# A change to a kernel

A Trainium2 kernel in Tile for eight cores. Each change is traced through the code before it is run; then its result is given, and at the end why.

## The inputs

From the reference program:

~~~python
kernel_name = 'mk_adj_ffn_d2_adj_r2_a0d0bd'
~~~

The reference program's inputs, by name, type and shape, before any split over the cores:

~~~text
x: bfloat16 [5000, 128]
adj: bfloat16 [5000, 5000]
L0_gnn_h0: bfloat16 [5000, 128]
L0_gnn_y: bfloat16 [5000, 16]
L0_ffn_Wr: bfloat16 [128, 8]
L0_ffn_W1s: bfloat16 [128, 512]
L0_ffn_b1s: bfloat16 [512]
L0_ffn_W2s: bfloat16 [512, 128]
L0_ffn_b2s: bfloat16 [128]
L0_ffn_W1p: bfloat16 [8, 128, 512]
L0_ffn_b1p: bfloat16 [8, 512]
L0_ffn_W2p: bfloat16 [8, 512, 128]
L0_ffn_b2p: bfloat16 [8, 128]
L1_gnn_weight: bfloat16 [257, 128]
L1_gnn_bias: bfloat16 [128]
L1_ffn_gate_w: bfloat16 [128, 8]
L1_ffn_gate_b: bfloat16 [8]
L1_ffn_W1: bfloat16 [8, 128, 256]
L1_ffn_b1: bfloat16 [8, 256]
L1_ffn_W2: bfloat16 [8, 256, 128]
L1_ffn_b2: bfloat16 [8, 128]
~~~

## The kernel

This version passes the check below.

~~~python
import concourse.bass as bass
from concourse import mybir
from concourse.masks import make_identity
ACT = mybir.ActivationFunctionType
ALU = mybir.AluOpType
AX = mybir.AxisListType
BF = mybir.dt.bfloat16
F32 = mybir.dt.float32
U32 = mybir.dt.uint32
HF = mybir.dt.float16
P = 125
T = 5
R = 8
NT = P * T
D = 128
FS = 512
H1 = 256
E = 8
WC = FS + FS // R + H1
GROUPS = ((0, 3), (3, 5))
ON_ACT = (1, 3)
def input_shard_spec():
    X = ("core_a", "core_b", "hbm")
    return {
        "x": (X, None),
        "L0_gnn_h0": (X, None),
        "L0_ffn_W1s": (None, X),
        "L0_ffn_b1s": (X,),
        "L0_ffn_W1p": (X, None, None),
        "L0_ffn_b1p": (X, None),
        "L1_ffn_W1": (X, None, None),
        "L1_ffn_b1": (X, None),
    }
def kernel(tc, ins, outs):
    nc = tc.nc
    out = outs[0]
    adj = ins["adj"]
    y = ins["L0_gnn_y"]
    C = y.shape[1]
    PS = bass.MemoryType.PSUM
    with tc.tile_pool(name="c", bufs=1) as cp, \
         tc.tile_pool(name="w", bufs=2) as wp, \
         tc.tile_pool(name="ps", bufs=2, space=PS) as pp:
        def sb(shape, dt, name, tag=None):
            return cp.tile(shape, dt, name=name, tag=tag or name)
        def psA(shape, dt, name):
            return pp.tile(shape, dt, name=name, tag="A")
        def psM(shape, dt, name):
            return pp.tile(shape, dt, name=name, tag="M", bufs=3)
        def psD(shape, dt, name):
            return pp.tile(shape, dt, name=name, tag="DG", bufs=1)
        NOSYNC = mybir.DependencyInfo(mybir.DependencyClass.NoSync, mybir.DependencyReason.DATA)
        SYNC = mybir.DependencyInfo(mybir.DependencyClass.Sync, mybir.DependencyReason.DATA)
        pe = [None]
        def mm(*a, **k):
            pe[0] = nc.tensor.matmul(*a, **k)
            return pe[0]
        def tr(*a, **k):
            pe[0] = nc.tensor.transpose(*a, **k)
            return pe[0]
        def after(inst, first, info=NOSYNC):
            tc.add_manual_dep(inst.ins, first.ins.name, info, reason="issue order")
        xj = sb([P, T, D], BF, "xj")
        nc.sync.dma_start(out=xj[:], in_=ins["x"].rearrange("(t p) d -> p t d", t=T))
        yl = sb([P, R * T, C], BF, "yl")
        yv = y.rearrange("(k p) c -> p k c", p=P)
        nc.sync.dma_start(out=yl[:, :16], in_=yv[:, :16])
        pid = nc.sync.partition_id()
        row0 = nc.sync.snap(pid * NT)
        ylo = sb([P, T, C], BF, "ylo")
        for ta, tb in GROUPS:
            nc.sync.dma_start(out=ylo[:, ta:tb], in_=y[bass.ds(row0 + ta * P, (tb - ta) * P), :]
                              .rearrange("(p t) c -> p t c", t=tb - ta))
        def load_rows(gi, r):
            ta, tb = GROUPS[gi]
            rc = wp.tile([P, 3, NT], BF, name="rc", tag="rc", bufs=8)
            d = nc.sync.dma_start(out=rc[:, :tb - ta], in_=adj[bass.ds(row0 + ta * P, (tb - ta) * P), r * NT:(r + 1) * NT]
                                  .rearrange("(p t) j -> p t j", t=tb - ta))
            return rc, d
        lead = [max(0, 256 - (tb - ta) * P) for ta, tb in GROUPS]
        def load_cols(gi, r):
            ta, tb = GROUPS[gi]
            n = (tb - ta) * P + lead[gi]
            bc = wp.tile([P, 3, NT], BF, name="bc", tag="rc", bufs=8)
            bc = bc.rearrange("p a b -> p (a b)")[:, :T * n].rearrange("p (t i) -> p t i", t=T)
            lo = ta * P - lead[gi]
            d = nc.sync.dma_start(out=bc, in_=adj[r * NT:(r + 1) * NT, bass.ds(row0 + lo, n)]
                                  .rearrange("(t p) i -> p t i", t=T))
            return bc, d
        queue = [("r", g, r) for g in range(len(GROUPS)) for r in range(R)] + [("c", g, r) for g in range(len(GROUPS)) for r in range(R)]
        big = {}
        def pump(upto):
            while queue and len(big) < upto:
                q = queue.pop(0)
                big[q] = load_rows(*q[1:]) if q[0] == "r" else load_cols(*q[1:])
        pump(2)
        ident = sb([128, 128], BF, "ident")
        make_identity(nc, ident[:])
        ident16 = sb([128, 128], HF, "ident16")
        nc.vector.tensor_copy(ident16[:], ident[:])
        ident32 = sb([128, 128], F32, "ident32")
        nc.vector.tensor_copy(ident32[:], ident[:])
        rowsel = sb([128, 8], F32, "rowsel")
        nc.vector.tensor_reduce(rowsel[:], ident.rearrange("p (s c) -> p s c", c=16), AX.X, ALU.add)
        zero = sb([128, 512], BF, "zero")
        nc.gpsimd.memset(zero[:], 0.0)
        onec = sb([P, 128], BF, "onec")
        nc.vector.memset(onec[:], 1.0)
        cen = sb([128, 128], BF, "cen")
        nc.vector.tensor_scalar(cen[:], ident[:], -1.0 / D, None, ALU.add)
        onesr = sb([1, 128], BF, "onesr")
        nc.vector.memset(onesr[:], 1.0 / D)
        phalf = sb([P, T], F32, "phalf")
        nc.gpsimd.memset(phalf[:], -0.5)
        gel = sb([1, P], BF, "gel")
        nc.scalar.activation(gel[:], onec[:1, :P], ACT.Gelu)
        iota8 = sb([P, E], F32, "iota8")
        nc.gpsimd.iota(iota8[:], pattern=[[1, E]], base=0, channel_multiplier=0,
                       allow_small_or_imprecise_dtypes=True)
        def ln_stats(src, k, nm):
            st = wp.tile([P, T, 6], F32, name="st" + nm, tag="st")
            mv = wp.tile([P, T, 2], F32, name="mv" + nm, tag="mv")
            for t in range(k):
                nc.vector.bn_stats(st[:, t, :], src[:, t, :])
                nc.vector.bn_aggr(mv[:, t, :], st[:, t, :])
            rs = wp.tile([P, T, 1], F32, name="rs" + nm, tag="rs")
            ve = wp.tile([P, T], F32, name="ve" + nm, tag="ve")
            nc.vector.tensor_scalar(ve[:, :k], mv[:, :k, 1], 1e-5, None, ALU.add)
            nc.gpsimd.tensor_tensor(rs[:, :k, 0], ve[:, :k], phalf[:, :k], ALU.pow)
            return mv, rs
        XA = D + 1
        xa0 = sb([P, T, XA], HF, "xa0")
        nc.gpsimd.memset(xa0[:, :, D:XA], 1.0)
        mv, rs = ln_stats(xj, T, "0")
        for t in range(T):
            xa_last = nc.vector.tensor_scalar(xa0[:, t, :D], xj[:, t, :], mv[:, t, 0:1], rs[:, t, 0:1],
                                    ALU.subtract, ALU.mult)
        warm = psM([128, 512], F32, "warm")
        for i in range(14):
            mm(warm[:, :512], zero[:, :128], zero[:], start=True, stop=True)
        xall = sb([P, R, T * XA], HF, "xall", tag="xall")
        with tc.collective(replica_groups=[list(range(R))], shared_outs=[xall[:]], sems=1) as cc:
            (sx,) = cc.sems
            nx = cc.remote_dma_broadcast_einops(xall[:], xa0.rearrange("p t d -> p (t d)"), remote_sem=sx,
                                                repeat="R p f -> S p R f")
            cc.wait_inc(sx, nx, acquire=[xall[:]])
        ypo = sb([P, T, 8, C], BF, "ypo")
        nc.vector.tensor_copy(ypo[:], ylo[:].unsqueeze(2).to_broadcast([P, T, 8, C]))
        yps = psA([128, T, P + 3], BF, "yps")
        for q in range(T):
            tr(yps[:, q, :P], ypo[:, q].rearrange("p a c -> p (a c)"), ident[:P, :P])
        yTo = sb([128, NT], BF, "yTo")
        nc.vector.tensor_copy(yTo.rearrange("c (t p) -> c t p", t=T), yps[:, :, :P])
        yr = sb([128, 8, NT], BF, "yr")
        def make_yr(gi):
            a, b = GROUPS[gi][0] * P, GROUPS[gi][1] * P
            for s8 in range(8):
                nc.vector.tensor_scalar(yr[:, s8, a:b], yTo[:, a:b], rowsel[:, s8:s8 + 1], None, ALU.mult)
        make_yr(0)
        yT = sb([128, T, P], BF, "yT")
        def make_yT(a, b):
            yps = psA([128, T, P + 3], BF, "yps")
            for q in range(a, b):
                tr(yps[:, q, :P], yl.rearrange("p k c -> p (k c)")[:, q * 128:(q + 1) * 128],
                                    ident[:P, :P])
            nc.scalar.activation(yT[:, a:b], yps[:, a:b, :P], ACT.Copy)
        make_yT(0, 2)
        wown = sb([128, WC], HF, "wown")
        wr32 = sb([128, 2 * E], F32, "wr32")
        wall = sb([128, R, WC], HF, "wall")
        wsh = sb([128, 4, R, FS // R // 4], HF, "wsh")
        wshf = wsh.rearrange("d c r f -> d (c r f)")
        def prepare_w1():
            for lo, hi, parts in ((0, FS, ((0, FS, 4),)), (FS, WC, ((FS, FS + 64, 4), (FS + 64, WC, 2)))):
                wps = psM([128, 512], F32, "wps")
                mm(wps[:, :hi - lo], cen[:], wq[:, lo:hi], start=True, stop=False)
                mm(wps[:, :hi - lo], onesr[:], bq[:, lo:hi], start=False, stop=True)
                for a, b, c in parts:
                    nc.scalar.activation(wown[:, a:b].rearrange("d (c f) -> d c f", c=c),
                                         wps[:, a - lo:b - lo].rearrange("d (f c) -> d c f", c=c), ACT.Copy)
            with tc.collective(replica_groups=[list(range(R))], shared_outs=[wall[:]], sems=1) as cc:
                (sw,) = cc.sems
                nw = cc.remote_dma_broadcast_einops(wall[:], wown[:], remote_sem=sw, repeat="R p f -> S p R f")
                cc.wait_inc(sw, nw, acquire=[wall[:]])
            nc.gpsimd.tensor_copy(wsh[:], wall[:, :, FS:FS + 64].rearrange("d r (c f) -> d c r f", c=4))
        w2p = sb([128, E, 4, D], BF, "w2p")
        w2s = sb([128, 4, D], BF, "w2s")
        b2 = sb([128, D], BF, "b2")
        nc.gpsimd.memset(b2[:], 0.0)
        v2 = sb([128, E, 2, D], BF, "v2")
        b2b = sb([128, D], BF, "b2b")
        nc.gpsimd.memset(b2b[:], 0.0)
        b2h = sb([128, D], HF, "b2h")
        gw = sb([128, 2, D], BF, "gw")
        gwe = sb([P, D], BF, "gwe")
        gb = sb([P, D], BF, "gb")
        xo = sb([P, T, D], BF, "xo")
        h0 = sb([P, T, D], BF, "h0")
        x1 = sb([P, T, D], F32, "x1")
        def load_w2():
            for ta, tb in GROUPS:
                for dst, src in ((xo, "x"), (h0, "L0_gnn_h0")):
                    nc.sync.dma_start(out=dst[:, ta:tb], in_=ins[src][ta * P:tb * P, :]
                                      .rearrange("(p t) d -> p t d", t=tb - ta))
            nc.sync.dma_start(out=w2p[:], in_=ins["L0_ffn_W2p"].rearrange("e (f c) d -> f e c d", c=4))
            nc.sync.dma_start(out=w2s[:], in_=ins["L0_ffn_W2s"].rearrange("(f c) d -> f c d", c=4))
            nc.sync.dma_start(out=b2b[:E, :], in_=ins["L1_ffn_b2"][:, :])
            nc.sync.dma_start(out=b2[:E, :], in_=ins["L0_ffn_b2p"][:, :])
            nc.sync.dma_start(out=b2[E:E + 1, :], in_=ins["L0_ffn_b2s"].rearrange("(o f) -> o f", o=1))
        def late(a):
            for inst in (nc.vector.tensor_copy(wr32[:], wr[:]),
                         nc.vector.tensor_copy(b2h[:], b2b[:]),
                         nc.vector.scalar_tensor_tensor(x1[:], h0[:], 0.1, xo[:], ALU.mult, ALU.add)):
                after(inst, am_inst[0])
        am_inst = [None]
        def load_w3():
            nc.sync.dma_start(out=gw[:], in_=ins["L1_gnn_weight"][0:256, :].rearrange("(a d) o -> d a o", a=2))
            nc.sync.dma_start(out=gwe[:], in_=ins["L1_gnn_weight"][256:257, :].partition_broadcast(P))
            nc.sync.dma_start(out=gb[:], in_=ins["L1_gnn_bias"].rearrange("(o f) -> o f", o=1).partition_broadcast(P))
            nc.sync.dma_start(out=v2[:], in_=ins["L1_ffn_W2"].rearrange("e (f c) d -> f e c d", c=2))
        fillers = []
        def fill(ns):
            while ns > 0 and fillers:
                try:
                    ns -= next(fillers[0])
                except StopIteration:
                    fillers.pop(0)
        def run(gen):
            for gap in gen:
                fill(gap)
        def bank(gi, name):
            tl = pp.tile([P, 512], F32, name=name, tag="S%d" % gi, bufs=1)
            mm(tl[:], zero[:, :P], zero[:], start=True, stop=False, skip_group_check=True)
            return tl
        def load_w1(gate):
            after(nc.sync.dma_start(out=wq[:, :FS], in_=ins["L0_ffn_W1p"][0]), gate, SYNC)
            nc.sync.dma_start(out=wq[:, FS:FS + 64], in_=ins["L0_ffn_W1s"][:, :])
            nc.sync.dma_start(out=wq[:, FS + 64:], in_=ins["L1_ffn_W1"][0])
            nc.sync.dma_start(out=bq[:, :FS], in_=ins["L0_ffn_b1p"][:, :])
            nc.sync.dma_start(out=bq[:, FS:FS + 64], in_=ins["L0_ffn_b1s"].rearrange("(o f) -> o f", o=1))
            nc.sync.dma_start(out=bq[:, FS + 64:], in_=ins["L1_ffn_b1"][:, :])
            nc.sync.dma_start(out=wr[:, :E], in_=ins["L0_ffn_Wr"][:, :])
            nc.sync.dma_start(out=wr[:, E:], in_=ins["L1_ffn_gate_w"][:, :])
            nc.sync.dma_start(out=br[:], in_=ins["L1_ffn_gate_b"].rearrange("(o f) -> o f", o=1).partition_broadcast(P))
        pump(3)
        d = nc.sync.dma_start(out=yl[:, 16:], in_=yv[:, 16:])
        after(d, xa_last, SYNC)
        wq = sb([128, WC], BF, "wq")
        bq = sb([1, WC], BF, "bq")
        wr = sb([128, 2 * E], BF, "wr")
        br = sb([P, E], BF, "br")
        load_w1(xa_last)
        pump(6)
        for i in (3, 4, 5):
            after(big[("r", 0, i)][1], xa_last, SYNC)
        at = sb([P, R * T, NT], BF, "at")
        Sb = {}
        def phase1(gi, hooks):
            ta, tb = GROUPS[gi]
            k = tb - ta
            n = k * P
            kk = 512 // n
            S = Sb[gi] = bank(gi, "S%d" % gi)
            pend = []
            last = [None]
            def drain(keep):
                while len(pend) > keep:
                    js, am = pend.pop(0)
                    for a, j in enumerate(js):
                        for t in range(k):
                            last[0] = mm(S[:, t * XA:(t + 1) * XA], am[:, a * n + t * P:a * n + (t + 1) * P],
                                             xall[:, j // T, (j % T) * XA:(j % T + 1) * XA],
                                             start=False, stop=(j == R * T - 1), skip_group_check=True)
            for i, j0 in enumerate(range(0, R * T, kk)):
                js = list(range(j0, min(j0 + kk, R * T)))
                if j0 in hooks:
                    hooks[j0]()
                pump(gi * R + j0 // T + 6)
                aps = psA([P, kk * k, P + 3], BF, "aps")
                for a, j in enumerate(js):
                    rc = big[("r", gi, j // T)][0]
                    u = j % T
                    for t in range(k):
                        ti = tr(aps[:, a * k + t, :P], rc[:, t, u * P:(u + 1) * P], ident[:P, :P])
                        if last[0] is not None:
                            after(ti, last[0])
                mps = psM([P, 512], F32, "mps")
                for a, j in enumerate(js):
                    mm(mps[:, a * n:(a + 1) * n], yT[:, j // 8, :], yr[:, j % 8, ta * P:tb * P],
                                     start=True, stop=True, skip_group_check=True)
                m = len(js)
                dst = at[:, j0:j0 + m, ta * P:tb * P]
                nc.scalar.activation(dst.rearrange("j a (t p) -> j a t p", p=P),
                                     aps[:, :m * k, :P].rearrange("j (a t) p -> j a t p", t=k), ACT.Copy)
                am = wp.tile([P, 512], BF, name="am", tag="am", bufs=10)
                am_inst[0] = nc.vector.tensor_tensor(am[:, :m * n].rearrange("j (a i) -> j a i", i=n),
                                        mps[:, :m * n].rearrange("j (a i) -> j a i", i=n), dst, ALU.mult)
                pend.append((js, am))
                drain(2 if gi or i >= 12 else 7)
                yield m * k * 200
            drain(0)
            yield 100
        def normed_T(src, k, nm):
            mv, rs = ln_stats(src, k, nm)
            xs = wp.tile([P, 3, D], F32, name="xs" + nm, tag="xs")
            for t in range(k):
                nc.vector.tensor_scalar(xs[:, t, :], src[:, t, :], mv[:, t, 0:1], rs[:, t, 0:1],
                                        ALU.subtract, ALU.mult)
            yield 5000
            tp = psA([128, 512], F32, "tp" + nm)
            for t in range(k):
                tr(tp[:, t * P:(t + 1) * P], xs[:, t, :], ident32[:P, :P])
            n = k * P
            xT = wp.tile([128, 3 * P], HF, name="xT" + nm, tag="xT", bufs=2)
            nc.scalar.activation(xT[:, :n], tp[:, :n], ACT.Copy, bias=1.0)
            xT32 = wp.tile([128, 3 * P], F32, name="xT32" + nm, tag="xT32", bufs=2)
            nc.vector.tensor_copy(xT32[:, :n], tp[:, :n])
            yield 700
            return xT, xT32
        gbf = sb([P, T, 128], HF, "gbf")
        nc.gpsimd.memset(gbf[:], 0.0)
        nc.gpsimd.memset(gbf[:, :, E:E + 1], 1.0)
        def route(xT, k, layer, nm):
            lps = (psD if layer else psA)([P, T, E], F32, "lps" + nm)
            for t in range(k):
                mm(lps[:, t, :], xT[:, t * P:(t + 1) * P], wr32[:, layer * E:(layer + 1) * E],
                                 start=True, stop=True)
            lg = wp.tile([P, T, E], F32, name="lg" + nm, tag="lg")
            if layer == 0:
                nc.vector.tensor_copy(lg[:, :k, :], lps[:, :k, :])
            else:
                nc.vector.tensor_tensor(lg[:, :k, :], lps[:, :k, :], br[:].unsqueeze(1).to_broadcast([P, k, E]), ALU.add)
            mx = wp.tile([P, T, 8], F32, name="mx" + nm, tag="mx")
            ix = wp.tile([P, T, 8], U32, name="ix" + nm, tag="ix")
            w = wp.tile([P, T, 3], F32, name="w" + nm, tag="w")
            ex = wp.tile([P, T, E], F32, name="ex" + nm, tag="ex")
            for t in range(k):
                nc.vector.max(mx[:, t, :], lg[:, t, :])
            if layer == 0:
                nc.vector.tensor_tensor(w[:, :k, 2], mx[:, :k, 0], mx[:, :k, 1], ALU.subtract)
                nc.scalar.activation(w[:, :k, 2], w[:, :k, 2], ACT.Tanh, scale=0.5)
            else:
                nc.vector.tensor_tensor(ex[:, :k, :], lg[:, :k, :], mx[:, :k, 0:1].to_broadcast([P, k, E]), ALU.subtract)
                nc.scalar.activation(ex[:, :k, :], ex[:, :k, :], ACT.Tanh, scale=0.5)
            for t in range(k):
                nc.vector.max_index(ix[:, t, :], mx[:, t, :], lg[:, t, :])
            g = wp.tile([P, T, E], F32, name="g" + nm, tag="g")
            o2 = wp.tile([P, T, E], F32, name="o2" + nm, tag="o2")
            io = iota8[:].unsqueeze(1).to_broadcast([P, k, E])
            nc.vector.tensor_tensor(g[:, :k, :], io, ix[:, :k, 0:1].to_broadcast([P, k, E]), ALU.is_equal)
            nc.vector.tensor_tensor(o2[:, :k, :], io, ix[:, :k, 1:2].to_broadcast([P, k, E]), ALU.is_equal)
            if layer == 0:
                nc.vector.tensor_scalar(w[:, :k, 0], w[:, :k, 2], 0.5, 0.5, ALU.mult, ALU.add)
                nc.vector.tensor_scalar(w[:, :k, 1], w[:, :k, 2], -0.5, 0.5, ALU.mult, ALU.add)
                nc.vector.tensor_tensor(g[:, :k, :], g[:, :k, :], w[:, :k, 0:1].to_broadcast([P, k, E]), ALU.mult)
                nc.vector.tensor_tensor(o2[:, :k, :], o2[:, :k, :], w[:, :k, 1:2].to_broadcast([P, k, E]), ALU.mult)
                nc.vector.tensor_tensor(g[:, :k, :], g[:, :k, :], o2[:, :k, :], ALU.add)
            else:
                nc.vector.tensor_tensor(g[:, :k, :], g[:, :k, :], o2[:, :k, :], ALU.add)
                nc.vector.tensor_scalar(lg[:, :k, :], ex[:, :k, :], -1.0, 1.0, ALU.mult, ALU.add)
                nc.vector.reciprocal(lg[:, :k, :], lg[:, :k, :])
                nc.vector.scalar_tensor_tensor(ex[:, :k, :], ex[:, :k, :], 1.0, lg[:, :k, :], ALU.add, ALU.mult)
                nc.vector.tensor_reduce(w[:, :k, 0], ex[:, :k, :], AX.X, ALU.add)
                nc.vector.tensor_tensor(g[:, :k, :], g[:, :k, :], ex[:, :k, :], ALU.mult)
                nc.vector.reciprocal(w[:, :k, 1], w[:, :k, 0])
                nc.vector.tensor_tensor(g[:, :k, :], g[:, :k, :], w[:, :k, 1:2].to_broadcast([P, k, E]), ALU.mult)
            return g
        def gates_T(g, ta, tb, nm):
            k = tb - ta
            nc.vector.tensor_copy(gbf[:, ta:tb, :E], g[:, :k, :])
            gps = psA([128, T, P + 3], HF, "gps" + nm)
            for t in range(k):
                tr(gps[:, t, :P], gbf[:, ta + t, :], ident16[:P, :P])
            gT = wp.tile([128, T * P], HF, name="gT" + nm, tag="gT", bufs=2)
            nc.vector.tensor_copy(gT[:, :k * P].rearrange("p (t i) -> p t i", i=P), gps[:, :k, :P])
            return gT
        def first(lhs, xT, n, nm):
            per = 512 // n
            h = wp.tile([128, 4 * 375], HF, name="h" + nm, tag="h", bufs=4)
            for i in range(0, 4, per):
                hp = psM([128, 512], F32, "hp" + nm)
                for c in range(per):
                    mm(hp[:, c * n:(c + 1) * n], lhs[i + c], xT[:, :n],
                                     start=True, stop=True, skip_group_check=True)
                nc.scalar.activation(h[:, i * n:(i + per) * n], hp[:, :per * n], ACT.Gelu)
            return h
        def feed0(xT, xT32, ta, k, nm, src, acc, gap):
            n = k * P
            units = [(0, wall[:, 0, :FS], w2p[:, 0]), (-1, wshf, w2s)]
            units += [(e, wall[:, e, :FS], w2p[:, e]) for e in range(1, E)]
            units = [(e, [w[:, c * 128:(c + 1) * 128] for c in range(4)], w2) for e, w, w2 in units]
            hs = [first(units[0][1], xT, n, nm)]
            g = route(xT32, k, 0, nm)
            base = src
            for i, (e, _, w2) in enumerate(units):
                if i + 1 < len(units):
                    hs.append(first(units[i + 1][1], xT, n, nm))
                yield gap
                h = hs.pop(0)
                if i == 1:
                    gT = gates_T(g, ta, ta + k, nm)
                yps = psA([P, 4, D], F32, "yps" + nm)
                for t in range(k):
                    for c in range(4):
                        mm(yps[:, t, :], h[:, c * n + t * P:c * n + (t + 1) * P], w2[:, c, :],
                                         start=(c == 0), stop=(c == 3 and e >= 0))
                    if e < 0:
                        mm(yps[:, t, :], gT[:, t * P:(t + 1) * P], b2[:], start=False, stop=True)
                if e < 0:
                    nc.vector.tensor_tensor(acc, yps[:, :k, :], base, ALU.add)
                else:
                    for t in range(k):
                        nc.vector.scalar_tensor_tensor(acc[:, t, :], yps[:, t, :], g[:, t, e:e + 1],
                                                       base[:, t, :], ALU.mult, ALU.add)
                base = acc
        zall = sb([P, R, T * D], HF, "zall")
        g2 = [zall[:, :, a * D:b * D] for a, b in GROUPS]
        x2 = sb([P, T, D], F32, "x2")
        x2n = sb([P, T, D], HF, "x2n")
        rl = sb([P, T, 2], F32, "rl")
        xqs = {}
        def stage2(gi, cc, gap):
            ta, tb = GROUPS[gi]
            k = tb - ta
            n = k * P
            nm = "a%d" % gi
            sv = Sb[gi][:, :k * XA].rearrange("p (t d) -> p t d", d=XA)
            nc.vector.tensor_scalar(rl[:, ta:tb, 0:1], sv[:, :, D:XA], 1e-12, None, ALU.max)
            nc.vector.reciprocal(rl[:, ta:tb, 1], rl[:, ta:tb, 0])
            nc.vector.tensor_scalar(rl[:, ta:tb, 1], rl[:, ta:tb, 1], 0.9, None, ALU.mult)
            for t in range(k):
                nc.vector.scalar_tensor_tensor(x1[:, ta + t, :], sv[:, t, :D], rl[:, ta + t, 1:2], x1[:, ta + t, :],
                                               ALU.mult, ALU.add)
            xT, xT32 = yield from normed_T(x1[:, ta:tb], k, nm)
            acc = x2[:, ta:tb]
            yield from feed0(xT, xT32, ta, k, nm, x1[:, ta:tb], acc, gap)
            mv, rs = ln_stats(acc, k, "b%d" % gi)
            for t in range(k):
                nc.vector.tensor_scalar(x2n[:, ta + t, :], acc[:, t, :], mv[:, t, 0:1], rs[:, t, 0:1],
                                        ALU.subtract, ALU.mult)
            yield 4000
            tp = psA([128, 4, 128], HF, "tq%d" % gi)
            for t in range(k):
                tr(tp[:, t, :P], x2n[:, ta + t, :], ident16[:P, :P])
            xj2 = sb([128, n], HF, "xj%d" % gi)
            nc.vector.tensor_copy(xj2.rearrange("d (p t) -> d t p", t=k), tp[:, :k, :P])
            xq = sb([128, k, P], HF, "xq%d" % gi)
            nc.scalar.activation(xq[:], tp[:, :k, :P], ACT.Copy)
            yield 700
            zp = psA([P, 4, D], F32, "zp%d" % gi)
            for t in range(k):
                mm(zp[:, t, :], xj2[:, t * P:(t + 1) * P], gw[:, 1, :], start=True, stop=True)
            z = sb([P, k, D], HF, "z%d" % gi)
            nc.scalar.activation(z[:], zp[:, :k, :], ACT.Copy)
            ni = cc.remote_dma_broadcast_einops(g2[gi], z.rearrange("p t d -> p (t d)"),
                                                remote_sem=cc.sems[gi], repeat="R p f -> S p R f")
            cc.wait_inc(cc.sems[gi], ni, acquire=[g2[gi]])
            xqs[gi] = xq
        ne = sb([P, T], F32, "ne")
        sel32 = sb([128, 32], F32, "sel32")
        nc.vector.tensor_reduce(sel32[:], ident.rearrange("p (c b) -> p b c", b=32), AX.X, ALU.add)
        def diagonal(gi):
            ta, tb = GROUPS[gi]
            k = tb - ta
            DG = pp.tile([128, 3, 32], F32, name="DG%d" % gi, tag="DG", bufs=1)
            step = 2 * T
            for j0 in range(0, R * T, step):
                pump((2 + gi) * R + j0 // T + 7)
                prev = pe[0]
                with tc.high_priority():
                    for j in range(j0, j0 + step):
                        bc = big[("c", gi, j // T)][0]
                        bv = bc[:, j % T, lead[gi]:].rearrange("j (p t) -> j t p", t=k)
                        for t in range(k):
                            for c in range(4):
                                a, b = 32 * c, min(32 * c + 32, P)
                                ci = mm(DG[a:b, t, :b - a], at[:, j, (ta + t) * P + a:(ta + t) * P + b], bv[:, t, a:b],
                                        start=(j == 0 and t == 0), stop=(j == R * T - 1), tile_position=(0, a),
                                        skip_group_check=True)
                                after(ci, prev)
                                prev = ci
                yield step * k * 25 + 220
            dgm = wp.tile([P, 3, 32], F32, name="dgm", bufs=1)
            nc.vector.memset(dgm[96:], 0.0)
            for a, b in ((0, 96), (96, P)):
                w = min(32, b - a)
                nc.vector.tensor_tensor(dgm[a:b, :k, :w], DG[a:b, :k, :w],
                                        sel32[a:b, :w].unsqueeze(1).to_broadcast([b - a, k, w]), ALU.mult)
            nc.vector.tensor_reduce(ne[:, ta:tb], dgm[:, :k, :], AX.X, ALU.add)
        Ob = {}
        pe_last = [None]
        def open_O(gi):
            ta, tb = GROUPS[gi]
            O = Ob[gi] = bank(gi, "O%d" % gi)
            for t in range(tb - ta):
                mm(O[:, t * D:(t + 1) * D], xqs[gi][:, t, :], gw[:, 0, :], start=False, stop=False,
                                 skip_group_check=True)
        def neighbours(gz, gi):
            za, zb = GROUPS[gz]
            ta, tb = GROUPS[gi]
            O = Ob[gi]
            for r in range(R):
                for v in range(za, zb):
                    for t in range(tb - ta):
                        pe_last[0] = mm(O[:, t * D:(t + 1) * D], at[:, r * T + v, (ta + t) * P:(ta + t + 1) * P],
                                         g2[gz][:, r, (v - za) * D:(v - za + 1) * D],
                                         start=False, stop=(gz == len(GROUPS) - 1 and r == R - 1 and v == zb - 1),
                                         skip_group_check=True)
                    yield (tb - ta) * 66
        def residual2(gi):
            ta, tb = GROUPS[gi]
            k = tb - ta
            nc.vector.tensor_tensor(x2[:, ta:tb], x2[:, ta:tb], gb[:].unsqueeze(1).to_broadcast([P, k, D]), ALU.add)
            for t in range(ta, tb):
                nc.vector.scalar_tensor_tensor(x2[:, t, :], gwe[:], ne[:, t:t + 1], x2[:, t, :], ALU.mult, ALU.add)
                mm(Ob[gi][:, (t - ta) * D:(t - ta + 1) * D], ident32[:P, :P], x2[:, t, :],
                                 start=False, stop=False, skip_group_check=True)
        oall = sb([P, R, T * D], BF, "oall", tag="xall")
        og = [oall[:, :, a * D:b * D] for a, b in GROUPS]
        x4 = sb([P, T, D], BF, "x4")
        def keep_warm(m):
            wt = psM([128, 512], F32, "wt")
            for _ in range(m):
                after(mm(wt[:], zero[:, :128], zero[:], start=True, stop=True), pe_last[0])
        def transposed(xs, k, xT, xT32, nm):
            n = k * P
            tp = psA([128, 512], F32, "tp" + nm)
            for t in range(k):
                pe_last[0] = tr(tp[:, t * P:(t + 1) * P], xs[:, t, :], ident32[:P, :P])
            nc.vector.tensor_copy(xT32, tp[:, :n])
            nc.scalar.activation(xT, tp[:, :n], ACT.Copy, bias=1.0)
        def stage4(cc):
            Os = [Ob[gi][:, :(b - a) * D].rearrange("p (t d) -> p t d", d=D) for gi, (a, b) in enumerate(GROUPS)]
            xT = sb([128, NT], HF, "xTd", tag="xj")
            xT32 = sb([128, NT], F32, "xT32d", tag="x1")
            acc = sb([P, T, D], F32, "acc", tag="x2")
            st = [ln_stats(Os[gi], b - a, "d%d" % gi) for gi, (a, b) in enumerate(GROUPS)]
            for gi, (ta, tb) in enumerate(GROUPS):
                keep_warm(5 if gi == 0 else 2)
                xs = wp.tile([P, 3, D], F32, name="xsd%d" % gi, tag="xs")
                mv, rs = st[gi]
                for t in range(tb - ta):
                    nc.vector.tensor_scalar(xs[:, t, :], Os[gi][:, t, :], mv[:, t, 0:1], rs[:, t, 0:1],
                                            ALU.subtract, ALU.mult)
                transposed(xs, tb - ta, xT[:, ta * P:tb * P], xT32[:, ta * P:tb * P], "d%d" % gi)
            g = route(xT32, T, 1, "d")
            blocks = [(0, 0), (1, 0), (2, 0), (3, 0), (0, 1), (1, 1), (2, 1), (3, 1)]
            hs = []
            def ahead(m):
                while len(hs) < min(m, len(blocks)):
                    u, gi = blocks[len(hs)]
                    ta, tb = GROUPS[gi]
                    lhs = [wall[:, 2 * u + c // 2, FS + 64 + (c % 2) * 128:FS + 64 + (c % 2) * 128 + 128] for c in range(4)]
                    hs.append(first(lhs, xT[:, ta * P:tb * P], (tb - ta) * P, "d%d%d" % (u, gi)))
            held = []
            def add_held(keep):
                while len(held) > keep:
                    gj, yv = held.pop(0)
                    for t in range(GROUPS[gj][1] - GROUPS[gj][0]):
                        mm(Os[gj][:, t, :], ident16[:P, :P], yv[:, t, :], start=False, stop=True,
                                         skip_group_check=True)
            ahead(2)
            seen = set()
            for i, (u, gi) in enumerate(blocks):
                ta, tb = GROUPS[gi]
                k = tb - ta
                n = k * P
                nm = "d%d%d" % (u, gi)
                ahead(i + 4)
                h = hs[i]
                for b in range(2):
                    e = 2 * u + b
                    on_act = e in ON_ACT
                    yps = (psD if on_act else psA)([P, 4, D], F32, "yps" + nm)
                    for t in range(k):
                        for c in range(2):
                            o = (b * 2 + c) * n + t * P
                            mm(yps[:, t, :], h[:, o:o + P], v2[:, e, c, :], start=(c == 0), stop=(c == 1))
                    if on_act:
                        yv = wp.tile([P, 3, D], HF, name="yv" + nm, tag="yv", bufs=2)
                        for t in range(k):
                            nc.scalar.activation(yv[:, t, :], yps[:, t, :], ACT.Copy, scale=g[:, ta + t, e:e + 1])
                        held.append((gi, yv))
                    else:
                        for t in range(k):
                            if gi not in seen:
                                nc.vector.tensor_scalar(acc[:, ta + t, :], yps[:, t, :], g[:, ta + t, e:e + 1], None, ALU.mult)
                            else:
                                nc.vector.scalar_tensor_tensor(acc[:, ta + t, :], yps[:, t, :], g[:, ta + t, e:e + 1],
                                                               acc[:, ta + t, :], ALU.mult, ALU.add)
                        seen.add(gi)
                    add_held(1)
                if i == 1:
                    gT = gates_T(g, 0, T, "d")
                    for gj, (a, b) in enumerate(GROUPS):
                        for t in range(a, b):
                            mm(Os[gj][:, t - a, :], gT[:, t * P:(t + 1) * P], b2h[:], start=False, stop=False,
                                             skip_group_check=True)
                if u == 3:
                    add_held(0)
                    nc.vector.tensor_tensor(x4[:, ta:tb], Os[gi], acc[:, ta:tb], ALU.add)
                    ni = cc.remote_dma_broadcast_einops(og[gi], x4[:, ta:tb].rearrange("p t d -> p (t d)"),
                                                        remote_sem=cc.sems[gi], repeat="R p f -> S p R f")
                    cc.wait_inc(cc.sems[gi], ni, acquire=[og[gi]])
                    nc.sync.dma_start(out=out.rearrange("(r n) d -> r n d", r=R)[:, ta * P:tb * P, :]
                                      .rearrange("r (p t) d -> p r (t d)", t=k), in_=og[gi])
        run(phase1(0, {13: lambda: make_yT(2, 5), 17: prepare_w1, 25: load_w2, 34: lambda: make_yr(1), 39: lambda: late(0)}))
        with tc.collective(replica_groups=[list(range(R))], shared_outs=[zall[:]], sems=len(GROUPS)) as cc:
            fillers.append(phase1(1, {20: load_w3}))
            run(stage2(0, cc, 600))
            fill(1e9)
            pump(22)
            fillers.append(diagonal(0))
            def mid():
                open_O(0)
                yield 100
                yield from neighbours(0, 0)
                yield from diagonal(1)
            fillers.append(mid())
            run(stage2(1, cc, 600))
        open_O(1)
        run(neighbours(0, 1))
        residual2(0)
        fill(1e9)
        residual2(1)
        run(neighbours(1, 0))
        fillers.append(neighbours(1, 1))
        with tc.collective(replica_groups=[list(range(R))], shared_outs=[oall[:]], sems=len(GROUPS)) as cc:
            fill(1e9)
            stage4(cc)
~~~

## The check

Each version is built for the chip and then run in the instruction-level simulator with its race detector on. The run must end, and the outputs must be finite and agree with the reference within bounds. A version can fail by a data race, a semaphore race, a deadlock, NaN or inf, wrong values, a read of memory that it has not written, or a refusal by the build. The simulator fills memory that was never written with NaN and refuses most reads of bytes that still belong to an earlier tile. Tile gives a tile its slot at its first write; tiles of one tag take their slots in the order in which the code first writes them, while other ready work may be reordered; a deadlock over slots is found when the kernel is built. The race detector takes semaphore waits and drains, with what follows from them, as order. Queue order serves between TensorE's matmuls and transposes, except in the row-tile case below; on another engine it does not order a compute instruction's write after an earlier compute instruction's read, whatever the distance. It also counts as data races, when nothing orders them, two engines on one PSUM bank and 32-partition quadrant, reads included; two matmuls from different row tiles of one tiling mode into one bank and quadrant; and two Pool instructions in which different Q7 cores both read or both write the same 16 partitions, the cores being counted from each operand's start partition. A wait on an engine's compute instruction covers its earlier compute instructions. Most reads of SBUF or PSUM bytes last written under another tensor's name are refused, padding included.

## Change 1, to the kernel above

~~~diff
--- before.py
+++ after.py
@@ -73,7 +73,7 @@
                               .rearrange("(p t) c -> p t c", t=tb - ta))
         def load_rows(gi, r):
             ta, tb = GROUPS[gi]
-            rc = wp.tile([P, 3, NT], BF, name="rc", tag="rc", bufs=8)
+            rc = wp.tile([P, tb - ta, NT], BF, name="rc", tag="rc%d" % gi, bufs=5)
             d = nc.sync.dma_start(out=rc[:, :tb - ta], in_=adj[bass.ds(row0 + ta * P, (tb - ta) * P), r * NT:(r + 1) * NT]
                                   .rearrange("(p t) j -> p t j", t=tb - ta))
             return rc, d
@@ -81,13 +81,17 @@
         def load_cols(gi, r):
             ta, tb = GROUPS[gi]
             n = (tb - ta) * P + lead[gi]
-            bc = wp.tile([P, 3, NT], BF, name="bc", tag="rc", bufs=8)
-            bc = bc.rearrange("p a b -> p (a b)")[:, :T * n].rearrange("p (t i) -> p t i", t=T)
+            bc = wp.tile([P, T, n], BF, name="bc", tag="rc%d" % gi, bufs=5)
             lo = ta * P - lead[gi]
-            d = nc.sync.dma_start(out=bc, in_=adj[r * NT:(r + 1) * NT, bass.ds(row0 + lo, n)]
+            d = nc.sync.dma_start(out=bc[:], in_=adj[r * NT:(r + 1) * NT, bass.ds(row0 + lo, n)]
                                   .rearrange("(t p) i -> p t i", t=T))
             return bc, d
-        queue = [("r", g, r) for g in range(len(GROUPS)) for r in range(R)] + [("c", g, r) for g in range(len(GROUPS)) for r in range(R)]
+        queue = [("r", 0, r) for r in range(R)]
+        queue += [q for r in range(R) for q in (("r", 1, r), ("c", 0, r - 2))[:2 if 2 <= r < 7 else 1]]
+        queue += [("c", 0, r) for r in range(5, R)] + [("c", 1, r) for r in range(R)]
+        def need(q):
+            while q not in big:
+                pump(len(big) + 1)
         big = {}
         def pump(upto):
             while queue and len(big) < upto:
@@ -250,8 +254,8 @@
         wr = sb([128, 2 * E], BF, "wr")
         br = sb([P, E], BF, "br")
         load_w1(xa_last)
-        pump(6)
-        for i in (3, 4, 5):
+        pump(5)
+        for i in (3, 4):
             after(big[("r", 0, i)][1], xa_last, SYNC)
         at = sb([P, R * T, NT], BF, "at")
         Sb = {}
@@ -275,7 +279,10 @@
                 js = list(range(j0, min(j0 + kk, R * T)))
                 if j0 in hooks:
                     hooks[j0]()
-                pump(gi * R + j0 // T + 6)
+                r = min(R - 1, j0 // T + 4)
+                need(("r", gi, r))
+                if j0 // T > R - 4 and gi == 0:
+                    need(("r", 1, j0 // T - R + 4))
                 aps = psA([P, kk * k, P + 3], BF, "aps")
                 for a, j in enumerate(js):
                     rc = big[("r", gi, j // T)][0]
@@ -292,7 +299,7 @@
                 dst = at[:, j0:j0 + m, ta * P:tb * P]
                 nc.scalar.activation(dst.rearrange("j a (t p) -> j a t p", p=P),
                                      aps[:, :m * k, :P].rearrange("j (a t) p -> j a t p", t=k), ACT.Copy)
-                am = wp.tile([P, 512], BF, name="am", tag="am", bufs=10)
+                am = wp.tile([P, 512], BF, name="am", tag="am", bufs=9)
                 am_inst[0] = nc.vector.tensor_tensor(am[:, :m * n].rearrange("j (a i) -> j a i", i=n),
                                         mps[:, :m * n].rearrange("j (a i) -> j a i", i=n), dst, ALU.mult)
                 pend.append((js, am))
@@ -465,7 +472,7 @@
             DG = pp.tile([128, 3, 32], F32, name="DG%d" % gi, tag="DG", bufs=1)
             step = 2 * T
             for j0 in range(0, R * T, step):
-                pump((2 + gi) * R + j0 // T + 7)
+                need(("c", gi, min(R - 1, j0 // T + 4)))
                 prev = pe[0]
                 with tc.high_priority():
                     for j in range(j0, j0 + step):
@@ -609,7 +616,6 @@
             fillers.append(phase1(1, {20: load_w3}))
             run(stage2(0, cc, 600))
             fill(1e9)
-            pump(22)
             fillers.append(diagonal(0))
             def mid():
                 open_O(0)
@@ -617,7 +623,7 @@
                 yield from neighbours(0, 0)
                 yield from diagonal(1)
             fillers.append(mid())
-            run(stage2(1, cc, 600))
+            run(stage2(1, cc, 0))
         open_O(1)
         run(neighbours(0, 1))
         residual2(0)
~~~

### Trace

1. The hunks in order:
 - `load_rows`: shape `[P, tb - ta, NT]`, tag `rc0`/`rc1`, 5 slots each, instead of one tag `rc` with 8.
 - `load_cols`: tile `[P, T, n]` directly, same two tags; the flattened view goes.
 - `queue`: rows of group 1 interleaved with columns of group 0; new helper `need`.
 - Start: `pump(5)` and SYNC edges on row loads 3, 4 only.
 - `phase1`: `need` replaces `pump`.
 - `am`: 10 slots become 9.
 - `diagonal`: `need` replaces `pump`.
 - `pump(22)` removed.
 - `stage2(1, cc, 600)` becomes gap 0.

2. Shapes and bounds. `lead` is [0, 6]. Group 0: a row tile has 3*625 = 1875 elements, a column tile 5*375 = 1875. Group 1: 2*625 = 1250 and 5*256 = 1280. A tag takes its largest tile, so slots are 3750 and 2560 bytes. Group 1 columns start at `lo` = 375-6 = 369 and end at 625, inside the shard's columns. The DMA fills all of `bc[:]`. The row DMA's `rc[:, :tb - ta]` is now the whole tile. `phase1` reads `rc[:, t, ...]` with t < k, and `diagonal` reads `bc[:, j % T, lead[gi]:]`, 375 or 250 elements, divisible by k. Each reader therefore sees bytes written under its own tile's name, even though the slot previously held another.

3. Queue contents. The second line gives r1_0, r1_1, r1_2, c0_0, r1_3, c0_1, r1_4, c0_2, r1_5, c0_3, r1_6, c0_4, r1_7. The third gives c0_5..7 and c1_0..7. That is 8+13+3+8 = 32, each item once. `need` loops until its key is in `big`; nothing is ever removed from `big`, and every key asked for is in the queue, so the Python loop ends. `big` and `pump` are bound before the first call.

4. Start of the stream. `pump(2)`, `pump(3)`, `pump(5)` emit r0_0..r0_4, exactly the five slots of `rc0`. The loop over (3, 4) finds its keys. Does r0_5, which lost its edge to `xa_last`, need it for correctness? It writes only a slot of `rc0` and waits for r0_0's readers; `xa_last` writes `xa0`. The edge shaped DMA timing, not data.

5. Could a load in `phase1(0)` wait for a reader emitted later? Here kk = 1.
 - j0=0: `need(r0_4)`, present.
 - j0=5: r0_5 takes r0_0's slot; r0_0's transposes were emitted at j0=0..4.
 - j0=15: r0_7 takes r0_2's slot, read at 10..14.
 - j0=25, 30, 35: `j0 // T > 4` holds, so `need` asks for r1_1, r1_2, r1_3. The first emits r1_0 and r1_1, the last emits c0_0 before r1_3. c0_0 is the ninth `rc0` tile and takes r0_3's slot, read at 15..19. r1_0..3 have fresh slots.
All waits point backwards.

6. `phase1(1)`, kk = 2.
 - j0=0: emits c0_1 (r0_4's slot) and r1_4 (fifth fresh slot).
 - j0=4 reads j = 4, 5, i.e. r1_0 and r1_1, both loaded.
 - j0=6: `6//5+4` = 5, emits c0_2 (r0_5's slot) and r1_5 (r1_0's slot; last read of r1_0 is j=4, emitted).
 - j0=10: c0_3 and r1_6, on r0_6 and r1_1 (j ≤ 9).
 - j0=16: c0_4 and r1_7, on r0_7 and r1_2 (j ≤ 14).
So c0_0..c0_4 hold all five `rc0` slots while `phase1(1)` needs nothing more from `rc0`. The tag split closes this possible block: group 1 rows never queue behind unread group 0 columns for a slot.

7. `diagonal(0)`, step 10, after `fill(1e9)` has finished `phase1(1)`.
 - j0=0: `need(c0_4)` present; reads c0_0, c0_1.
 - j0=10: c0_5 and c0_6 take the slots of c0_0 and c0_1, whose matmuls were just emitted.
 - j0=20: c0_7 takes c0_2's slot, read at j0=10; reads c0_4, c0_5.
 - j0=30: reads c0_6, c0_7.
Removing `pump(22)` loses nothing, because each key is forced before it is read.

8. `diagonal(1)`. j0=0: c1_0..c1_4 take the slots of r1_3..r1_7, all read in `phase1(1)`. j0=10: c1_5, c1_6 follow c1_0, c1_1. j0=20: c1_7 follows c1_2. In every case the reader precedes the load in code order. Tags are first written in code order and the manual edges (`after(ti, last[0])`, `after(ci, prev)`) also point backwards, so no cycle can form, whatever ready work moves.

9. `am` with 9 slots. `drain(7)` leaves 7 pending; the next trip allocates an eighth before draining. Group 0 thus has at most 8 live, and `drain(0)` empties the list before group 1, which keeps 2. Nine suffice.

10. Gap 0. `fill(0)` does nothing, so `feed0` of group 1 advances no filler. The yields 5000, 700, 4000, 700 remain. At 5000 `diagonal(0)` yields 970 four times and ends; `mid` runs `open_O(0)` and about six trips of `neighbours(0, 0)`. The later yields spend up to 5400 more: about 18 trips at 198, then the start of `diagonal(1)`. Is anything then used before it is made? `Ob[0]` is set in that first fill, before `residual2(0)`. `ne[:, 0:3]` is written by the finished `diagonal(0)`. `run(neighbours(0, 1))` fills 132 per trip, which completes `diagonal(1)` before `residual2(1)` reads `ne[:, 3:5]`. `xqs[0]` is set at the end of `stage2(0)`; `open_O(1)` follows `stage2(1)`.

11. PSUM under that new order: `A` 2, `M` 3, `DG` 1, `S0` and `S1` 1 each, eight banks. O0 and O1 are opened by a start=True matmul over their own bank, and all later ones accumulate; the Trainium skill's PSUM page says such a first matmul clears bits over its whole bank, and each O owns its bank. Reordering additions between `neighbours(0, 0)` and others changes only rounding.

12. Space, in bytes per partition, padded to 32, taking C = 16 (8C must be the 128 rows of `yps`). The `c` pool: up to `gel`/`iota8` 5888; `xa0`, `xall`, `ypo`, `yTo`, `yr`, `yT` bring 31392; `wown` to `wsh` 47456; `w2p` to `gb` 62560; `xo`, `h0`, `x1` 67680; `wq`, `bq`, `wr`, `br` 71072; `at` 50016 gives 121088; `gbf`, `zall`, `x2`, `x2n`, `rl` 136512; `xj*`, `xq*`, `z*` 140352; `ne`, `sel32`, `x4` 141792. The `w` pool: `rc0` 5*3776 = 18880, `rc1` 5*2560 = 12800, `am` 9216, `h` 12032, `xs` 3072, `xT` 1536, `xT32` 3008, `gT` 2560, `yv` 1536, `dgm` 384, small tags 2560: 67584. Total 209376. The Trainium skill's SBUF page gives about 208 KiB usable, so about 3,400 remain. Against the passing code the change is 31680 - 30208 - 1024 = +448. Hidden allocations by helpers are not printed; only ones between about 3,400 and 3,900 bytes would tip it.

13. Collectives: `neighbours(0, 0)` is still emitted after the `wait_inc` of `stage2(0)`, so its reads of `zall` stay acquired. No semaphore or `cc` line changes.

14. Weighing: no slot cycle, no unwritten read, no missing key. The riskiest new access is c0_5 over c0_0's slot, closed by `need(("c", gi, min(R - 1, j0 // T + 4)))`, which asks for it only at j0=10, after c0_0's matmuls. The remaining doubt is the tight SBUF total. The forecast is a pass.

Verdict before the run: it passes the check (chance of passing: 85 in 100).

### Result

The version passed the check.

## Why change 1 passed

A near version deadlocked:

~~~text
concourse.bass_interp.DeadlockException: Deadlock detected!
Tile dgm_2654 (needed by I-2655, InstMemset from kernel.py::490) is waiting for a slot of tag 'dgm' (without tag= or offset=, a tile's tag is its name) of pool 'w' (bufs=1); all of that tag's slots are held by dgm_1983.
Tile O1_2566 (needed by I-2567, InstMatmult from kernel.py::56) is waiting for a slot of tag 'S1' of pool 'ps' (bufs=1); all of that tag's slots are held by S1_825.
Tile bc_902 (needed by I-903, InstDMACopy from kernel.py::86) is waiting for a slot of tag 'rc0' of pool 'w' (bufs=5); all of that tag's slots are held by bc_592, bc_656, bc_728, bc_827, bc_868.
[cut]
~~~

From that version to this one:

~~~diff
--- before.py
+++ after.py
@@ -88,5 +88,6 @@
             return bc, d
         queue = [("r", 0, r) for r in range(R)]
-        queue += [q for r in range(R) for q in (("r", 1, r), ("c", 0, r))] + [("c", 1, r) for r in range(R)]
+        queue += [q for r in range(R) for q in (("r", 1, r), ("c", 0, r - 2))[:2 if 2 <= r < 7 else 1]]
+        queue += [("c", 0, r) for r in range(5, R)] + [("c", 1, r) for r in range(R)]
         def need(q):
             while q not in big:
~~~

The change splits the load slots into `rc0` and `rc1`, five each, but all loads still come from one list, in order. The risk is a group 0 column load that needs a sixth `rc0` slot before the last group 1 row load.

The slice `("c", 0, r - 2))[:2 if 2 <= r < 7 else 1]` keeps this right. Only c0_0..c0_4 precede r1_7, and c0_5 follows it. When c0_5 is issued at j0=10 of `diagonal(0)`, c0_0's readers are already in the code.

The near version paired c0_r with every r1_r. There `need(("r", gi, r))` at j0=10 of `phase1(1)` asks for r1_6 and so first issues c0_5. This fits the message: `bc_902` is the sixth `bc`, and five earlier ones hold `rc0`.

Their readers in `diagonal(0)` come after `phase1(1)` and are tied behind TensorE work by `after(ci, prev)`. That work likely needs r1_6, queued behind c0_5 on `nc.sync`; the message is cut there. `S1_825` and `dgm_1983` not being freed are likely consequences.

The deciding rule, that a tile waits for a slot until an earlier tile's readers are done, comes from the message and the code.

The trace in hindsight. The forecast was right. Step 6 decided it: its trips show c0_4 before r1_7 and no sixth column load during `phase1(1)`.

Step 6 is false in "The tag split closes this possible block": the near version has the same split and five slots and deadlocked. The queue slice closes it.

Step 14 is false in "closed by `need(("c", gi, min(R - 1, j0 // T + 4)))`": the near version has that call too, yet issued c0_5 earlier, from `phase1`'s `need`. The queue order is again what holds.

The slot counts, fill counts and the SBUF sum recount as written. The pass settles the doubt in step 12 about hidden allocations, for the build. A chip run is not run.

To carry over. When loads of several slot tags leave one ordered list and stay queued in that order on one engine, count for each tag how many tiles whose readers come in a later phase precede the last load that an earlier phase needs, and check that this never exceeds the slots of the tag, and stays below them where the earlier phase still needs a load of that tag behind those tiles; separate tags alone do not prevent the block there.
